# A change to a kernel

A Trainium2 kernel in Tile. Each change is traced through the code before it is run; then its result is given, and at the end why.

## The inputs

From the reference program:

~~~python
kernel_name = 'mk_metaformer_d2_conv_nchw128_e9d46f'
~~~

The reference program's inputs, by name, type and shape:

~~~text
x: float32 [4, 128, 64, 64]
L0_conv_Wq: float32 [128, 128]
L0_conv_bq: float32 [128]
L0_conv_Wk: float32 [128, 128]
L0_conv_bk: float32 [128]
L0_conv_Wv: float32 [128, 128]
L0_conv_bv: float32 [128]
L0_conv_Wo: float32 [128, 128]
L0_conv_bo: float32 [128]
L0_conv_off_dw_w: float32 [32, 1, 7, 7]
L0_conv_off_dw_b: float32 [32]
L0_conv_ln_w: float32 [32]
L0_conv_ln_b: float32 [32]
L0_conv_off_pw_w: float32 [2, 32]
L0_conv_rpe_w: float32 [128, 1, 3, 3]
L0_conv_rpe_b: float32 [128]
L0_ffn_W: float32 [128, 128]
L0_ffn_V: float32 [128, 128]
L0_ffn_gamma: float32 [128]
L0_ffn_beta: float32 [128]
L1_conv_W_in: float32 [8, 128, 512]
L1_conv_conv_w: float32 [8, 256, 4]
L1_conv_conv_b: float32 [8, 256]
L1_conv_W_xproj: float32 [8, 256, 40]
L1_conv_W_dt: float32 [8, 8, 256]
L1_conv_b_dt: float32 [8, 256]
L1_conv_A_log: float32 [8, 256, 16]
L1_conv_D_skip: float32 [8, 256]
L1_conv_W_out: float32 [8, 256, 128]
L1_conv_rms_w: float32 [8, 128]
L1_ffn_gate_w: float32 [64, 128]
L1_ffn_gate_b: float32 [64]
L1_ffn_weight1: float32 [64, 129, 512]
L1_ffn_weight2: float32 [64, 513, 128]
~~~

## The kernel

This version passes the check below. Parts that the changes do not touch are left out, as marked.

~~~python
from contextlib import ExitStack
import concourse.bass as bass
import concourse.tile as tile
from concourse import mybir
from concourse._compat import with_exitstack
from concourse.masks import make_identity
F32 = mybir.dt.float32
AF = mybir.ActivationFunctionType
ALU = mybir.AluOpType
AX = mybir.AxisListType
EXP_LN = "natural_log_exp_and_others"
PSUM = bass.MemoryType.PSUM
DRAM = bass.MemoryType.DRAM
P = 128
B = 4
H = W = 64
L = H * W
G = 4
HD = P // G
K = 7
BLK = 512
ROWS = BLK // W
NBLK = L // BLK
TC = 16
KR, KC = ROWS + K - 1, TC + K - 1
NKEY = KR * KC
CH_ROWS = (5, 5, 4)
CHK = CH_ROWS[0] * KC
NPAD = len(CH_ROWS) * CHK
DEPTH = 8
NH = 2
DI = NH * P
NS = 16
RK = 8
DC = 4
TL = 512
NCK = L // TL
E = 64
HID = 512
NHC = HID // P
RT = 128
V_BQ, V_BK, V_BV, V_BO, V_DWB, V_LNW, V_LNB, V_RPEB, V_GAMMA, V_BETA, V_GATEB, V_N = range(12)
class Ops:
    def __init__(self, nc, const):
        self.nc = nc
        self.ident = const.tile([P, P], F32, name="ident")
        make_identity(nc, self.ident)
        self.avg = const.tile([P, P], F32, name="avg")
        nc.vector.memset(self.avg, 1.0 / P)
        self.one = const.tile([P, 1], F32, name="one")
        nc.vector.memset(self.one, 1.0)
        self.eps5 = const.tile([P, 1], F32, name="eps5")
        nc.vector.memset(self.eps5, 1e-5)
        self.eps6 = const.tile([P, 1], F32, name="eps6")
        nc.vector.memset(self.eps6, 1e-6)
    def rstd(self, out, var, eps):
        self.nc.scalar.activation(out, var, AF.Ln, bias=eps)
        self.nc.scalar.activation(out, out, AF.Exp, scale=-0.5)
    def norm(self, out, x, n, avg, eps, work, psum, tag="mm"):
        nc = self.nc
        mean = psum.tile([P, n], F32, tag=tag, name="mean")
        nc.tensor.matmul(mean, avg, x, start=True, stop=True)
        xm = work.tile([P, n], F32, tag="xm", name="xm")
        nc.vector.tensor_tensor(xm, x, mean, ALU.subtract)
        sq = work.tile([P, n], F32, tag="sq", name="sq")
        nc.gpsimd.tensor_tensor(sq, xm, xm, ALU.mult)
        var = psum.tile([P, n], F32, tag=tag, name="var")
        nc.tensor.matmul(var, avg, sq, start=True, stop=True)
        r = work.tile([P, n], F32, tag="rstd", name="rstd")
# ... lines 70 to 75 left out
def rows(ap, a=ROWS):
    return ap.rearrange("p (a b) -> p a b", a=a)
def conv_layer(tc, ops, I, x1_d, wx_d, stats):
    nc = tc.nc
    with ExitStack() as ctx:
        c = ctx.enter_context(tc.tile_pool(name="l0c", bufs=1))
        big = ctx.enter_context(tc.tile_pool(name="l0big", bufs=1))
        w = ctx.enter_context(tc.tile_pool(name="l0w", bufs=2))
        ps = ctx.enter_context(tc.tile_pool(name="l0ps", bufs=3, space=PSUM))
        ps_l = ctx.enter_context(tc.tile_pool(name="l0psl", bufs=2, space=PSUM))
        ps_t = ctx.enter_context(tc.tile_pool(name="l0pst", bufs=2, space=PSUM))
        ps_a = ctx.enter_context(tc.tile_pool(name="l0psa", bufs=1, space=PSUM))
        vec = c.tile([P, V_N], F32, name="vec")
        nc.sync.dma_start(out=vec, in_=I["vec"])
        proj = c.tile([P, 5, P], F32, name="proj")
        nc.sync.dma_start(out=proj, in_=I["proj"])
        wq, wk, wv, wo, wf = (proj[:, i, :] for i in range(5))
        dww = c.tile([P, K * K], F32, name="dww")
        nc.sync.dma_start(out=dww, in_=I["dw"])
        rpe = c.tile([P, 9], F32, name="rpe")
        nc.sync.dma_start(out=rpe, in_=I["rpe"])
        offw = c.tile([P, 2, P], F32, name="offw")
        nc.sync.dma_start(out=offw, in_=I["offw"])
        mask = c.tile([P, 9, NKEY], F32, name="mask")
        nc.sync.dma_start(out=mask, in_=I["mask"])
        def col(i):
            return vec[:, i : i + 1]
        gavg = c.tile([P, P], F32, name="gavg")
# ... lines 104 to 106 left out
        rwo = c.tile([P, 9, P], F32, name="rwo")
        for t in range(9):
            nc.vector.tensor_scalar(rwo[:, t, :], wo, rpe[:, t : t + 1], None, ALU.mult)
        exps = [c.tile([P, NPAD], F32, name=f"exps{i}") for i in range(6)]
# ... lines 111 to 113 left out
        scale = HD**-0.5
        for b in range(B):
            xn = big.tile([P, H + 1, W + 1], F32, tag="xn", name="xn")
            nc.gpsimd.memset(xn[:, H, :], 0.0)
            nc.gpsimd.memset(xn[:, 0:H, W : W + 1], 0.0)
            qp = big.tile([P, H + 6, W + 6], F32, tag="qp", name="qp", bufs=2)
# ... lines 120 to 123 left out
            qt = big.tile([P, NBLK, W // TC, ROWS * TC], F32, tag="qt", name="qt")
            kt = big.tile([P, H, W], F32, tag="kt", name="kt")
            vt = big.tile([P, H, W], F32, tag="vt", name="vt")
            for i in range(NBLK):
                r = i * ROWS
                xb = w.tile([P, BLK], F32, tag="xb", name="xb")
                nc.sync.dma_start(out=xb, in_=I["x"][:, b, i * BLK : (i + 1) * BLK])
                ops.norm(xn[:, r : r + ROWS, 0:W], xb, BLK, ops.avg, ops.eps6, w, ps)
                pq = ps.tile([P, BLK], F32, tag="mm", name="pq")
# ... lines 133 to 143 left out
            for i in range(NBLK):
                r = i * ROWS
                acc = w.tile([P, BLK], F32, tag="acc", name="acc")
# ... lines 147 to 159 left out
                on = w.tile([P, BLK], F32, tag="on", name="on")
# ... lines 161 to 163 left out
                for ax in range(2):
                    po = ps.tile([P, BLK], F32, tag="mm", name="po")
                    nc.tensor.matmul(po, offw[:, ax, :], on, start=True, stop=True)
                    f = w.tile([P, BLK], F32, tag=f"frac{ax}", name="f")
# ... lines 168 to 172 left out
                for dy, eng in ((0, nc.gpsimd), (1, nc.vector)):
                    left = xn[:, r + dy : r + dy + ROWS, 0:W]
                    right = xn[:, r + dy : r + dy + ROWS, 1 : W + 1]
                    t = w.tile([P, BLK], F32, tag=f"lerp{dy}", name="t")
# ... lines 177 to 184 left out
                for wt, bias, to in ((wk, V_BK, kt), (wv, V_BV, vt)):
                    pk = ps.tile([P, BLK], F32, tag="mm", name="pk")
# ... lines 187 to 190 left out
            for i in range(NBLK):
                r = i * ROWS
                r0 = min(max(r - 3, 0), H - KR)
                sblk = w.tile([P, ROWS, W], F32, tag="sblk", name="sblk")
                for j in range(W // TC):
# ... lines 196 to 198 left out
                    vw = w.tile([P, KR, KC], F32, tag="vw", name="vw")
                    nc.gpsimd.tensor_copy(vw, vt[:, r0 : r0 + KR, c0 : c0 + KC])
                    vw = vw.rearrange("p a b -> p (a b)")
                    pv = ps_t.tile([P, 3, P], F32, tag="tr", name="pv")
                    vk = w.tile([P, 3, P], F32, tag="vk", name="vk")
# ... lines 204 to 211 left out
                    top = w.tile([P, G], F32, tag="top", name="top", bufs=3)
                    tot = w.tile([P, G], F32, tag="tot", name="tot", bufs=3)
                    pa = ps_a.tile([P, P], F32, tag="pa", name="pa")
                    for g in range(G):
                        ch = slice(g * HD, (g + 1) * HD)
                        pl = ps_l.tile([P, NKEY], F32, tag="pl", name="pl")
# ... lines 218 to 224 left out
                        lg = w.tile([P, NKEY], F32, tag="lg", name="lg")
# ... lines 226 to 242 left out
                        pt = ps_t.tile([P, 3, P], F32, tag="tr", name="pt")
# ... lines 244 to 247 left out
                        at = w.tile([P, 3, P], F32, tag="at", name="at")
# ... lines 249 to 258 left out
                    att = w.tile([P, P], F32, tag="att", name="att")
# ... lines 260 to 265 left out
                    pt = ps_t.tile([P, 3, P], F32, tag="tr", name="pt")
# ... lines 267 to 274 left out
                po = ps.tile([P, BLK], F32, tag="mm", name="po")
# ... lines 276 to 288 left out
                xr = w.tile([P, BLK], F32, tag="xb", name="xr")
                nc.sync.dma_start(out=xr, in_=I["x"][here])
                x1 = w.tile([P, BLK], F32, tag="x1", name="x1")
                nc.vector.scalar_tensor_tensor(x1, po, col(V_BO), xr, ALU.add, ALU.add)
                nc.sync.dma_start(out=x1_d[here], in_=x1)
                tn = w.tile([P, BLK], F32, tag="on", name="tn")
                ops.norm(tn, x1, BLK, ops.avg, ops.eps5, w, ps)
                pw = ps.tile([P, BLK], F32, tag="mm", name="pw")
                nc.tensor.matmul(pw, wf, tn, start=True, stop=True)
                wx = w.tile([P, BLK], F32, tag="wx", name="wx")
# ... lines 299 to 301 left out
def recurrence(tc, ops, I, stats, wx_d, x1_d, x2_d):
    nc = tc.nc
    with ExitStack() as ctx:
        c = ctx.enter_context(tc.tile_pool(name="rc", bufs=1))
        w = ctx.enter_context(tc.tile_pool(name="rw", bufs=3))
        ps = ctx.enter_context(tc.tile_pool(name="rps", bufs=2, space=PSUM))
        vt = c.tile([P, P], F32, name="vt")
        nc.sync.dma_start(out=vt, in_=I["V"])
        vec = c.tile([P, V_N], F32, name="vec")
        nc.sync.dma_start(out=vec, in_=I["vec"])
        mv = c.tile([P, 2], F32, name="mv")
        nc.vector.bn_aggr(mv, stats.rearrange("p n s -> p (n s)"))
        sc = c.tile([P, 1], F32, name="sc")
        ops.rstd(sc, mv[:, 1:2], ops.eps5)
        nc.vector.tensor_tensor(sc, sc, vec[:, V_GAMMA : V_GAMMA + 1], ALU.mult)
        sh = c.tile([P, 1], F32, name="sh")
        nc.vector.tensor_tensor(sh, mv[:, 0:1], sc, ALU.mult)
        nc.vector.tensor_tensor(sh, vec[:, V_BETA : V_BETA + 1], sh, ALU.subtract)
        y0 = c.tile([P, B], F32, name="y0")
        nc.vector.memset(y0, 0.0)
        before = y0
        for n in range(L // RT):
            here = (slice(None), slice(None), slice(n * RT, (n + 1) * RT))
            wx = w.tile([P, B, RT], F32, tag="wx", name="wx")
            nc.sync.dma_start(out=wx, in_=wx_d[here])
            x1 = w.tile([P, B, RT], F32, tag="x1", name="x1")
            nc.sync.dma_start(out=x1, in_=x1_d[here])
            nc.vector.tensor_scalar(wx, wx, sc, sh, ALU.mult, ALU.add)
            p = ps.tile([P, RT, B], F32, tag="p", name="p")
            nc.tensor.matmul(
                p, ops.ident, wx.rearrange("p b t -> p t b"), start=True, stop=False,
                skip_group_check=True,
            )
            y = w.tile([P, RT, B], F32, tag="y", name="y")
            for t in range(RT):
                nc.tensor.matmul(
                    p[:, t, :], vt, before, start=False, stop=True, skip_group_check=True
                )
                nc.scalar.activation(y[:, t, :], p[:, t, :], AF.Sigmoid)
                before = y[:, t, :]
            nc.gpsimd.tensor_tensor(x1, x1, y.rearrange("p t b -> p b t"), ALU.add)
            nc.sync.dma_start(out=x2_d[here], in_=x1)
W_MADE = NH * P
W_I, W_Z, W_X, W_DT = 0, DI, 2 * DI, 2 * DI + NH * P
W_OUT, W_GIVEN = 3 * DI + NH * P, 3 * DI + 2 * NH * P
def mamba_weights(tc, ops, I, made_d):
    nc = tc.nc
    with tc.tile_pool(name="mw", bufs=2) as w:
        skip = w.tile([P, DEPTH, NH], F32, name="skip", bufs=1)
        nc.sync.dma_start(out=skip, in_=I["m_skip"])
        for l in range(DEPTH):
            made = w.tile([P, W_MADE], F32, tag="made", name="made")
            for h in range(NH):
                nc.vector.tensor_scalar(
                    made[:, h * P : (h + 1) * P], ops.ident, skip[:, l, h : h + 1], None, ALU.mult
                )
            nc.sync.dma_start(out=made_d[l], in_=made)
class Body:
    def __init__(self, ck, l, b):
        self.ck, self.l, self.b = ck, l, b
        self.Cb = {}
def mamba(tc, ops, I, made_d, x2_d, x3_d):
    nc = tc.nc
    NSLOT = NS // 2 * NH
    NB = TL // P
    HQ = TL // 2
    with ExitStack() as ctx:
        c = ctx.enter_context(tc.tile_pool(name="mc", bufs=1))
        wp = ctx.enter_context(tc.tile_pool(name="mwp", bufs=2))
        w1 = ctx.enter_context(tc.tile_pool(name="mw1", bufs=1))
        w = ctx.enter_context(tc.tile_pool(name="mwk", bufs=2))
        dap = ctx.enter_context(tc.tile_pool(name="mda", bufs=4))
        hsp = ctx.enter_context(tc.tile_pool(name="mhs", bufs=5))
        cbp = ctx.enter_context(tc.tile_pool(name="mcb", bufs=8))
        up = ctx.enter_context(tc.tile_pool(name="mu", bufs=6))
        dr = ctx.enter_context(tc.tile_pool(name="mdr", bufs=4, space=DRAM))
        psf = ctx.enter_context(tc.tile_pool(name="mpf", bufs=2, space=PSUM))
        psx = ctx.enter_context(tc.tile_pool(name="mpx", bufs=2, space=PSUM))
        psy = ctx.enter_context(tc.tile_pool(name="mpy", bufs=1, space=PSUM))
        cb = c.tile([P, DEPTH, NH], F32, name="cb")
        nc.sync.dma_start(out=cb, in_=I["m_cb"])
        bdt = c.tile([P, DEPTH, NH], F32, name="bdt")
        nc.sync.dma_start(out=bdt, in_=I["m_bdt"])
        rmsw = c.tile([P, DEPTH], F32, name="rmsw")
        nc.sync.dma_start(out=rmsw, in_=I["m_rms"])
        A = c.tile([P, DEPTH, NH, NS], F32, name="A")
# ... lines 388 to 390 left out
        i64 = c.tile([P, 64], F32, name="i64")
        nc.vector.tensor_tensor(i64, ops.ident[:, 0:64], ops.ident[:, 64:P], ALU.add)
        taps = c.tile([P, DEPTH, NH, DC], F32, name="taps")
        nc.sync.dma_start(out=taps, in_=I["m_taps"])
        tail = c.tile([P, DEPTH, B, NH, DC - 1], F32, name="tail")
        nc.vector.memset(tail, 0.0)
        state = c.tile([P, DEPTH, B, NH, NS], F32, name="state")
        nc.vector.memset(state, 0.0)
        us = {}
        weights = {}
        def bank():
            return psf.tile([P, TL], F32, tag="f", name="f")
        def blocks(ap):
            return ap.rearrange("p (q b t) -> p b q t", q=2, b=NB)
        def load(l):
            made = wp.tile([P, W_MADE], F32, tag="made", name="made")
            nc.sync.dma_start(out=made, in_=made_d[l])
            given = wp.tile([P, W_GIVEN], F32, tag="given", name="given")
            nc.sync.dma_start(out=given, in_=I["m_given"][l])
            weights[l] = made, given
        def start_a(o):
            o.x2 = w1.tile([P, TL], F32, tag="x2", name="x2")
            nc.sync.dma_start(out=o.x2, in_=x2_d[:, o.b, o.ck * TL : (o.ck + 1) * TL])
        def start_b(o):
            mean = bank()
            nc.tensor.matmul(mean, ops.avg, o.x2, start=True, stop=True)
            o.xm = w1.tile([P, TL], F32, tag="xm", name="xm")
            nc.vector.tensor_tensor(o.xm, o.x2, mean, ALU.subtract)
        def start_c(o):
            sq = w1.tile([P, TL], F32, tag="sq", name="sq")
            nc.scalar.activation(sq, o.xm, AF.Square)
            o.var = bank()
            nc.tensor.matmul(o.var, ops.avg, sq, start=True, stop=True)
            rstd(o.var, ops.eps6)
        def start_d(o):
            us[o.b] = up.tile([P, TL], F32, tag="u", name="u")
            nc.vector.tensor_tensor(us[o.b], o.xm, o.var, ALU.mult)
        def rstd(v, eps):
            r = w1.tile([P, TL], F32, tag="r", name="r")
            nc.scalar.activation(r, v, AF.Ln, bias=eps)
            nc.scalar.activation(v, r, AF.Exp, scale=-0.5)
        def proj(o, h):
            if h == 0:
                o.made, o.given = weights[o.l]
                o.u = us[o.b]
                o.xc = w.tile([P, NH, TL], F32, tag="xc", name="xc")
                o.v = {}
            v = o.v[h] = bank()
            at = W_I + h * P
            nc.tensor.matmul(v, o.given[:, at : at + P], o.u, start=True, stop=True)
            nc.scalar.activation(
                o.xc[:, h, :], v, AF.Copy, scale=taps[:, o.l, h, DC - 1 : DC]
            )
        def tap(o, h, k):
            x, tl = o.xc[:, h, :], tail[:, o.l, o.b, h, :]
            t = taps[:, o.l, h, DC - 1 - k : DC - k]
            nc.vector.scalar_tensor_tensor(
                x[:, k:], o.v[h][:, : TL - k], t, x[:, k:], ALU.mult, ALU.add
            )
            nc.vector.scalar_tensor_tensor(
                x[:, :k], tl[:, DC - 1 - k :], t, x[:, :k], ALU.mult, ALU.add
            )
            if k == DC - 1:
                nc.vector.tensor_copy(tl, o.v[h][:, TL - k :])
        def silu(o):
            o.gate = w.tile([P, NH, TL], F32, tag="gate", name="gate")
            for h in range(NH):
                x = o.xc[:, h, :]
                nc.scalar.activation(x, x, AF.Silu, bias=cb[:, o.l, h : h + 1])
            for h in range(NH):
                pz = bank()
                at = W_Z + h * P
                nc.tensor.matmul(pz, o.given[:, at : at + P], o.u, start=True, stop=True)
                nc.scalar.activation(o.gate[:, h, :], pz, AF.Silu)
            nc.scalar.preload_act_table_set(EXP_LN)
        def xproj(o):
            pd = bank()
            for h in range(NH):
                at = W_X + h * P
                nc.tensor.matmul(
                    pd, o.given[:, at : at + P], o.xc[:, h, :], start=h == 0, stop=h == NH - 1
                )
            o.dbl = w1.tile([P, NB, 2, 64], F32, tag="dbl", name="dbl")
            nc.scalar.copy(o.dbl, blocks(pd))
            o.c_d = dr.tile([NS, TL], F32, tag="c_d", name="c_d")
            for q in range(2):
                nc.sync.dma_start(
                    out=o.c_d[:, q * HQ : (q + 1) * HQ].rearrange("s (n t) -> s n t", n=NB),
                    in_=o.dbl[RK + NS : RK + 2 * NS, :, q, :],
                )
        def give_c(o, sp):
            o.Cb[sp] = cbp.tile([P, 2, TL], F32, tag="Cb", name="Cb")
            nc.sync.dma_start(
                out=o.Cb[sp], in_=o.c_d[2 * sp : 2 * sp + 2].partition_broadcast(P)
            )
        def step_proj(o):
            o.pt = {}
            for h in range(NH):
                o.pt[h] = bank()
                at = W_DT + h * P
                nc.tensor.matmul(
                    blocks(o.pt[h]), o.given[:, at : at + P], o.dbl, start=True, stop=True
                )
        def softplus(o):
            o.dt = w.tile([P, NH, TL], F32, tag="dt", name="dt")
            e = w1.tile([P, NH, TL], F32, tag="yTs", name="e")
            lg = w1.tile([P, NH, TL], F32, tag="dtx", name="lg")
            for h in range(NH):
                nc.scalar.activation(e[:, h, :], o.pt[h], AF.Abs, bias=bdt[:, o.l, h : h + 1])
                nc.vector.tensor_scalar(
                    o.dt[:, h, :], o.pt[h], bdt[:, o.l, h : h + 1], 0.0, ALU.add, ALU.max
                )
            nc.scalar.activation(e, e, AF.Exp, scale=-1.0)
            nc.scalar.activation(lg, e, AF.Ln, bias=ops.one)
            nc.gpsimd.tensor_tensor(o.dt, o.dt, lg, ALU.add)
            nc.vector.tensor_scalar(lg, e, 1.0, 1.0, ALU.add, ALU.subtract)
            nc.gpsimd.tensor_tensor(e, e, lg, ALU.subtract)
            nc.gpsimd.tensor_tensor(o.dt, o.dt, e, ALU.add)
        def step_x(o):
            o.dtx = w1.tile([P, NH, TL], F32, tag="dtx", name="dtx")
            for h in range(NH):
                to = o.dtx[:, h, :].rearrange("p (n q t) -> p n q t", n=NB, q=2)
                nc.gpsimd.tensor_tensor(
                    to, blocks(o.dt[:, h, :]), blocks(o.xc[:, h, :]), ALU.mult
                )
        def turn(o, h):
            if h == 0:
                o.dtxT = w.tile([P, NH, NB, P], F32, tag="dtxT", name="dtxT")
            p = bank()
            for n in range(NB):
                nc.tensor.transpose(
                    p[:, n * P : (n + 1) * P],
                    o.dtx[:, h, n * P : (n + 1) * P],
                    ops.ident,
                )
            nc.scalar.copy(o.dtxT[:, h].rearrange("p n d -> p (n d)"), p)
        def turn_b(o):
            o.BT = bank()
            for n in range(NB):
                nc.tensor.transpose(
                    o.BT[:, n * P : (n + 1) * P],
                    o.dbl[:, n].rearrange("p q t -> p (q t)"),
                    ops.ident,
                )
        def diag(o, n):
            if n == 0:
                o.diag = w.tile([P, NB, NS // 2, 64, 2], F32, tag="diag", name="diag")
            for k in range(2):
                at = n * P + RK + k
                nc.vector.tensor_tensor(
                    o.diag[:, n, :, :, k],
                    o.BT[:, at : at + NS : 2].unsqueeze(2).to_broadcast([P, NS // 2, 64]),
                    i64.unsqueeze(1).to_broadcast([P, NS // 2, 64]),
                    ALU.mult,
                )
        def decay(o, j):
            sp, h = divmod(j, NH)
            if j == 0:
                o.dA = {}
            o.dA[j] = dap.tile([P, 2, TL], F32, tag="dA", name="dA")
            for k in range(2):
                s = 2 * sp + k
                nc.scalar.activation(
                    o.dA[j][:, k, :], o.dt[:, h, :], AF.Exp, scale=A[:, o.l, h, s : s + 1]
                )
        def inputs(o, j):
            sp, h = divmod(j, NH)
            if j == 0:
                o.dBx = {}
            o.dBx[j] = psx.tile([P, TL, 2], F32, tag="dBx", name="dBx")
            for n in range(NB):
                for q in range(2):
                    at = q * HQ + n * 64
                    row = slice(q * 64, (q + 1) * 64)
                    nc.tensor.matmul(
                        o.dBx[j][:, at : at + 64, :],
                        o.dtxT[row, h, n, :],
                        o.diag[row, n, sp],
                        start=True,
                        stop=True,
                    )
        def scan(o, j):
            sp, h = divmod(j, NH)
            if j == 0:
                o.hs = {}
            hs = o.hs[j] = hsp.tile([P, 2, TL], F32, tag="hs", name="hs")
            for k in range(2):
                s = 2 * sp + k
                nc.vector.tensor_tensor_scan(
                    hs[:, k, :],
                    o.dA[j][:, k, :],
                    o.dBx[j][:, :, k],
                    state[:, o.l, o.b, h, s : s + 1],
                    ALU.mult,
                    ALU.add,
                )
        def times_c(o, j):
            sp, h = divmod(j, NH)
            hs = o.hs[j]
            nc.gpsimd.tensor_copy(
                state[:, o.l, o.b, h, 2 * sp : 2 * sp + 2].unsqueeze(2), hs[:, :, TL - 1 : TL]
            )
            nc.gpsimd.tensor_tensor(hs, hs, o.Cb[sp], ALU.mult)
        def skips(o):
            o.yT = psy.tile([P, NH, NB, P], F32, tag="yT", name="yT")
            for h in range(NH):
                at = h * P
                for n in range(NB):
                    nc.tensor.matmul(
                        o.yT[:, h, n, :],
                        o.xc[:, h, n * P : (n + 1) * P],
                        o.made[:, at : at + P],
                        start=n == 0,
                        stop=True,
                        skip_group_check=True,
                    )
        def add_up(o, j):
            h = j % NH
            for k in range(2):
                for n in range(NB):
                    nc.tensor.matmul(
                        o.yT[:, h, n, :],
                        o.hs[j][:, k, n * P : (n + 1) * P],
                        ops.ident,
                        start=False,
                        stop=True,
                        is_transpose=True,
                        skip_group_check=True,
                    )
        def leave(o):
            o.yTs = w1.tile([P, NH, TL], F32, tag="yTs", name="yTs")
            for h in range(NH):
                nc.scalar.copy(o.yTs[:, h, :], o.yT[:, h].rearrange("p n d -> p (n d)"))
            o.y = w1.tile([P, NH, TL], F32, tag="y", name="y")
        def turn_back(o, h):
            p = bank()
            for n in range(NB):
                nc.tensor.transpose(p[:, n * P : (n + 1) * P], o.yTs[:, h, n * P : (n + 1) * P], ops.ident)
            nc.vector.tensor_tensor(o.y[:, h, :], p, o.gate[:, h, :], ALU.mult)
        def out_proj(o):
            po = bank()
            for h in range(NH):
                at = W_OUT + h * P
                nc.tensor.matmul(
                    po, o.given[:, at : at + P], o.y[:, h, :], start=h == 0, stop=h == NH - 1
                )
            o.sq = w1.tile([P, TL], F32, tag="sq", name="sq")
            nc.scalar.activation(o.sq, po, AF.Square)
            o.pos = w1.tile([P, TL], F32, tag="pos", name="pos")
            nc.scalar.activation(o.pos, po, AF.Copy, scale=rmsw[:, o.l : o.l + 1])
        def rms(o):
            o.pm = bank()
            nc.tensor.matmul(o.pm, ops.avg, o.sq, start=True, stop=True)
            rstd(o.pm, ops.eps5)
        def rms_u(o):
            us[o.b] = up.tile([P, TL], F32, tag="u", name="u")
            nc.vector.tensor_tensor(us[o.b], o.pos, o.pm, ALU.mult)
        def end(o):
            here = (slice(None), o.b, slice(o.ck * TL, (o.ck + 1) * TL))
            x3 = w1.tile([P, TL], F32, tag="x3", name="x3")
            nc.sync.dma_start(out=x3, in_=x2_d[here])
            nc.gpsimd.tensor_tensor(x3, x3, us[o.b], ALU.add)
            nc.sync.dma_start(out=x3_d[here], in_=x3)
        bodies = [Body(ck, l, b) for ck in range(NCK) for l in range(DEPTH) for b in range(B)]
        def get(i):
            return bodies[i] if 0 <= i < len(bodies) else None
        def front(n, j):
            if j == 0:
                proj(n, 0)
                tap(n, 0, 1)
            elif j == 1:
                tap(n, 0, 2)
                tap(n, 0, 3)
                proj(n, 1)
            elif j == 2:
                tap(n, 1, 1)
                tap(n, 1, 2)
            elif j == 3:
                tap(n, 1, 3)
            elif j == 5:
                silu(n)
            elif j == 6:
                xproj(n)
            elif j == 8:
                step_proj(n)
            elif j == 9:
                softplus(n)
            elif j == 10:
                turn_b(n)
                step_x(n)
            elif j == 12:
                turn(n, 0)
            elif j == 13:
                turn(n, 1)
            if 10 <= j <= 13:
                diag(n, j - 10)
            if 8 <= j:
                give_c(n, j - 8)
        def last(q, j):
            if j == 1:
                leave(q)
            elif j == 2:
                turn_back(q, 0)
            elif j == 4:
                turn_back(q, 1)
            elif j == 7:
                out_proj(q)
            elif j == 10:
                rms(q)
            elif j == 11:
                rms_u(q)
            elif j == 12 and q.l == DEPTH - 1:
                end(q)
        def begin(s, j):
            if j == 8:
                start_a(s)
            elif j == 13:
                start_b(s)
            elif j == 14:
                start_c(s)
            elif j == 15:
                start_d(s)
# ... lines 713 to 716 left out
        for j in range(NSLOT):
            front(bodies[0], j)
        decay(bodies[0], 0)
        decay(bodies[0], 1)
        inputs(bodies[0], 0)
        for i in range(len(bodies) + 1):
# ... lines 723 to 725 left out
            for j in range(NSLOT):
                if o is not None:
# ... lines 728 to 735 left out
                    scan(o, j)
# ... lines 737 to 746 left out
                if q is not None:
# ... lines 748 to 750 left out
                if s is not None and s.l == 0:
                    begin(s, j)
def experts(tc, ops, I, x3_d, out):
    nc = tc.nc
    NT = L // P
    with ExitStack() as ctx:
        c = ctx.enter_context(tc.tile_pool(name="ec", bufs=1))
        big = ctx.enter_context(tc.tile_pool(name="eb", bufs=1))
        w = ctx.enter_context(tc.tile_pool(name="ew", bufs=2))
        wt = ctx.enter_context(tc.tile_pool(name="ewt", bufs=4))
        ps = ctx.enter_context(tc.tile_pool(name="eps", bufs=4, space=PSUM))
        ps_t = ctx.enter_context(tc.tile_pool(name="epst", bufs=2, space=PSUM))
        gate = c.tile([P, 2, P], F32, name="gate")
        nc.sync.dma_start(out=gate, in_=I["gate"])
        vec = c.tile([P, V_N], F32, name="vec")
        nc.sync.dma_start(out=vec, in_=I["vec"])
        b1 = c.tile([P, NHC, E], F32, name="b1")
        nc.sync.dma_start(out=b1, in_=I["b1"])
        b2 = c.tile([P, E], F32, name="b2")
        nc.sync.dma_start(out=b2, in_=I["b2"])
        pooled = c.tile([P, E, B], F32, name="pooled")
        picks = [big.tile([P, L], F32, name=f"pick{i}") for i in range(B // 2)]
        for pr in range(B // 2):
            lg = big.tile([P, L], F32, tag="lg", name="lg")
            tok = [big.tile([P, NT, P], F32, tag=f"tok{i}", name="tok") for i in range(2)]
            for i in range(NBLK):
                pg = ps.tile([P, BLK], F32, tag="pg", name="pg", bufs=2)
                for k in range(2):
                    x3 = w.tile([P, BLK], F32, tag="x3", name="x3")
# ... lines 780 to 782 left out
                    t = w.tile([P, BLK], F32, tag="t", name="t")
                    ops.norm(t, x3, BLK, ops.avg, ops.eps5, w, ps, tag="mm")
                    nc.tensor.matmul(pg, gate[:, k, :], t, start=k == 0, stop=k == 1)
                    pt = ps_t.tile([P, 4, P], F32, tag="pt", name="pt")
# ... lines 787 to 792 left out
            top = w.tile([P, 8], F32, tag="top", name="top")
            nc.vector.max(out=top, in_=lg)
            neg = w.tile([P, 1], F32, tag="neg", name="neg")
            nc.vector.tensor_scalar(neg, top[:, 0:1], -1.0, None, ALU.mult)
            tot = w.tile([P, 1], F32, tag="tot", name="tot")
# ... lines 798 to 800 left out
            best = w.tile([P, 8], F32, tag="best", name="best")
            nc.vector.max(out=best, in_=lg)
            rest = big.tile([P, L], F32, tag="rest", name="rest")
            nc.vector.match_replace(out=rest, in_to_replace=best, in_values=lg, imm_value=0.0)
            nc.gpsimd.tensor_tensor(picks[pr], lg, rest, ALU.subtract)
            pk = big.tile([P, NT, P], F32, tag="pk", name="pk")
            for q in range(NT // 4):
                pt = ps_t.tile([P, 4, P], F32, tag="pt", name="pt")
# ... lines 809 to 812 left out
            for k in range(2):
                pp = ps.tile([P, E], F32, tag="mm", name="pp")
# ... lines 815 to 820 left out
        ohT = c.tile([P, B, E], F32, name="ohT")
        NE = 16
        for q in range(E // NE):
            ph = ps.tile([P, NE, NHC, B], F32, tag="mm", name="ph")
            for n in range(NE):
                e = q * NE + n
                w1 = wt.tile([P, HID], F32, tag="w1", name="w1")
# ... lines 828 to 833 left out
            hid = w.tile([P, NE, NHC, B], F32, tag="hid", name="hid")
# ... lines 835 to 842 left out
            po = ps.tile([P, NE, B], F32, tag="mm", name="po")
            for n in range(NE):
                e = q * NE + n
                w2 = wt.tile([P, NHC, P], F32, tag="w2", name="w2")
# ... lines 847 to 859 left out
        for pr in range(B // 2):
            pt = ps_t.tile([P, 4, P], F32, tag="pt", name="pt")
# ... lines 862 to 864 left out
            for k in range(2):
                b = 2 * pr + k
                oh = w.tile([P, P], F32, tag="oh", name="oh")
                nc.vector.memset(oh, 0.0)
                nc.vector.tensor_copy(oh[k * E : (k + 1) * E, :], pt[k * E : (k + 1) * E, 0, :])
                for i in range(NBLK):
                    here = (slice(None), b, slice(i * BLK, (i + 1) * BLK))
                    po = ps.tile([P, BLK], F32, tag="mm", name="po")
# ... lines 873 to 875 left out
                    x3 = w.tile([P, BLK], F32, tag="x3", name="x3")
# ... lines 877 to 880 left out
def tile_kernel(ctx: ExitStack, tc: tile.TileContext, I, out):
    nc = tc.nc
    const = ctx.enter_context(tc.tile_pool(name="const", bufs=1))
    dram = ctx.enter_context(tc.tile_pool(name="scratch", bufs=1, space=DRAM))
    nc.scalar.preload_act_table_set(EXP_LN)
    ops = Ops(nc, const)
    stats = const.tile([P, B * NBLK, 6], F32, name="stats")
    x1_d = dram.tile([P, B, L], F32, name="x1_d")
    x2_d = dram.tile([P, B, L], F32, name="x2_d")
    x3_d = dram.tile([P, B, L], F32, name="x3_d")
    wx_d = dram.tile([P, B, L], F32, name="wx_d")
    made_d = dram.tile([DEPTH, P, W_MADE], F32, name="made_d")
    mamba_weights(tc, ops, I, made_d)
    conv_layer(tc, ops, I, x1_d, wx_d, stats)
    recurrence(tc, ops, I, stats, wx_d, x1_d, x2_d)
    with tc.manual_schedule():
        mamba(tc, ops, I, made_d, x2_d, x3_d)
    experts(tc, ops, I, x3_d, out)
def attention_masks():
    import numpy as np
    def seen(first, count, window, size):
        start = min(max(first - K // 2, 0), size - window)
        q = np.arange(first, first + count)
        k = np.arange(start, start + window)
        lo = np.clip(q - K // 2, 0, size - K)[:, None]
        return (k[None] >= lo) & (k[None] < lo + K)
    r = [seen(f, ROWS, KR, H) for f in (0, ROWS, H - ROWS)]
    c = [seen(f, TC, KC, W) for f in (0, TC, W - TC)]
    m = np.stack([np.einsum("ak,bl->abkl", x, y).reshape(P, NKEY) for x in r for y in c], axis=1)
    return np.where(m, np.float32(0), np.float32(-1e30)).astype(np.float32)
def layouts(a):
    import numpy as np
    def halves(v):
        return np.moveaxis(v.reshape(DEPTH, NH, P, *v.shape[2:]), 2, 0)
# ... lines 915 to 923 left out
    vec += [np.tile(f[f"L0_conv_{n}"], G) for n in ("off_dw_b", "ln_w", "ln_b")]
    vec += [f["L0_conv_rpe_b"], f["L0_ffn_gamma"], f["L0_ffn_beta"], np.tile(f["L1_ffn_gate_b"], 2)]
    o["vec"] = np.stack(vec, axis=1)
    o["dw"] = np.tile(f["L0_conv_off_dw_w"].reshape(HD, K * K), (G, 1))
# ... lines 928 to 936 left out
    given = np.zeros((DEPTH, P, W_GIVEN), np.float32)
# ... lines 938 to 950 left out
    gate = np.zeros((P, 2, P), np.float32)
# ... lines 952 to 959 left out
def kernel(**inputs):
# ... lines 961 to 963 left out
    arrays, I = {}, {}
    for name, a in layouts(inputs).items():
        arrays[f"in_{name}_dram"] = a
        I[name] = nc.dram_tensor(f"in_{name}_dram", a.shape, F32, kind="ExternalInput").ap()
    out = nc.dram_tensor("out_dram", (P, B, L), F32, kind="ExternalOutput").ap()
# ... lines 969 to 973 left out
~~~

## The check

Each version is built for the chip and then run in the instruction-level simulator with its race detector on. The run must end, and the outputs must be finite and agree with the reference within bounds. A version can fail by a data race, a semaphore race, a deadlock, NaN or inf, wrong values, a read of memory that it has not written, or a refusal by the build. The simulator fills memory that was never written with NaN and refuses most reads of bytes that still belong to an earlier tile. Tile gives a tile its slot at its first write; tiles of one tag take their slots in the order in which the code first writes them, while other ready work may be reordered; a deadlock over slots is found when the kernel is built.

## Change 1, to the kernel above

~~~diff
--- before.py
+++ after.py
@@ -341,39 +341,27 @@
                 before = y[:, t, :]
             nc.gpsimd.tensor_tensor(x1, x1, y.rearrange("p t b -> p b t"), ALU.add)
             nc.sync.dma_start(out=x2_d[here], in_=x1)
-W_MADE = NH * P
 W_I, W_Z, W_X, W_DT = 0, DI, 2 * DI, 2 * DI + NH * P
 W_OUT, W_GIVEN = 3 * DI + NH * P, 3 * DI + 2 * NH * P
-def mamba_weights(tc, ops, I, made_d):
-    nc = tc.nc
-    with tc.tile_pool(name="mw", bufs=2) as w:
-        skip = w.tile([P, DEPTH, NH], F32, name="skip", bufs=1)
-        nc.sync.dma_start(out=skip, in_=I["m_skip"])
-        for l in range(DEPTH):
-            made = w.tile([P, W_MADE], F32, tag="made", name="made")
-            for h in range(NH):
-                nc.vector.tensor_scalar(
-                    made[:, h * P : (h + 1) * P], ops.ident, skip[:, l, h : h + 1], None, ALU.mult
-                )
-            nc.sync.dma_start(out=made_d[l], in_=made)
 class Body:
     def __init__(self, ck, l, b):
         self.ck, self.l, self.b = ck, l, b
         self.Cb = {}
-def mamba(tc, ops, I, made_d, x2_d, x3_d):
+def mamba(tc, ops, I, x2_d, x3_d):
     nc = tc.nc
     NSLOT = NS // 2 * NH
     NB = TL // P
     HQ = TL // 2
+    SP_B = NS // 2 - 1
     with ExitStack() as ctx:
         c = ctx.enter_context(tc.tile_pool(name="mc", bufs=1))
         wp = ctx.enter_context(tc.tile_pool(name="mwp", bufs=2))
         w1 = ctx.enter_context(tc.tile_pool(name="mw1", bufs=1))
         w = ctx.enter_context(tc.tile_pool(name="mwk", bufs=2))
         dap = ctx.enter_context(tc.tile_pool(name="mda", bufs=4))
-        hsp = ctx.enter_context(tc.tile_pool(name="mhs", bufs=5))
+        hsp = ctx.enter_context(tc.tile_pool(name="mhs", bufs=6))
         cbp = ctx.enter_context(tc.tile_pool(name="mcb", bufs=8))
-        up = ctx.enter_context(tc.tile_pool(name="mu", bufs=6))
+        up = ctx.enter_context(tc.tile_pool(name="mu", bufs=5))
         dr = ctx.enter_context(tc.tile_pool(name="mdr", bufs=4, space=DRAM))
         psf = ctx.enter_context(tc.tile_pool(name="mpf", bufs=2, space=PSUM))
         psx = ctx.enter_context(tc.tile_pool(name="mpx", bufs=2, space=PSUM))
@@ -392,7 +380,9 @@
         nc.vector.tensor_tensor(i64, ops.ident[:, 0:64], ops.ident[:, 64:P], ALU.add)
         taps = c.tile([P, DEPTH, NH, DC], F32, name="taps")
         nc.sync.dma_start(out=taps, in_=I["m_taps"])
-        tail = c.tile([P, DEPTH, B, NH, DC - 1], F32, name="tail")
+        skip = c.tile([P, DEPTH, NH], F32, name="skip")
+        nc.sync.dma_start(out=skip, in_=I["m_skip"])
+        tail = c.tile([P, DEPTH, B, NH, 2 * DC - 3], F32, name="tail")
         nc.vector.memset(tail, 0.0)
         state = c.tile([P, DEPTH, B, NH, NS], F32, name="state")
         nc.vector.memset(state, 0.0)
@@ -403,11 +393,9 @@
         def blocks(ap):
             return ap.rearrange("p (q b t) -> p b q t", q=2, b=NB)
         def load(l):
-            made = wp.tile([P, W_MADE], F32, tag="made", name="made")
-            nc.sync.dma_start(out=made, in_=made_d[l])
             given = wp.tile([P, W_GIVEN], F32, tag="given", name="given")
             nc.sync.dma_start(out=given, in_=I["m_given"][l])
-            weights[l] = made, given
+            weights[l] = given
         def start_a(o):
             o.x2 = w1.tile([P, TL], F32, tag="x2", name="x2")
             nc.sync.dma_start(out=o.x2, in_=x2_d[:, o.b, o.ck * TL : (o.ck + 1) * TL])
@@ -429,31 +417,45 @@
             r = w1.tile([P, TL], F32, tag="r", name="r")
             nc.scalar.activation(r, v, AF.Ln, bias=eps)
             nc.scalar.activation(v, r, AF.Exp, scale=-0.5)
+        def edge(o):
+            o.edge = w.tile([P, NH, DC - 1], F32, tag="edge", name="edge")
+            part = w.tile([P, NH, DC - 1, DC - 1], F32, tag="part", name="part")
+            for h in range(NH):
+                tl = tail[:, o.l, o.b, h, :]
+                for k in range(DC - 1):
+                    nc.gpsimd.tensor_tensor(
+                        part[:, h, k, :],
+                        tl[:, k : k + DC - 1],
+                        taps[:, o.l, h, k : k + 1].to_broadcast([P, DC - 1]),
+                        ALU.mult,
+                    )
+            nc.gpsimd.tensor_tensor(o.edge, part[:, :, 0, :], part[:, :, 1, :], ALU.add)
+            nc.gpsimd.tensor_tensor(o.edge, o.edge, part[:, :, 2, :], ALU.add)
         def proj(o, h):
             if h == 0:
-                o.made, o.given = weights[o.l]
+                o.given = weights[o.l]
                 o.u = us[o.b]
                 o.xc = w.tile([P, NH, TL], F32, tag="xc", name="xc")
                 o.v = {}
             v = o.v[h] = bank()
             at = W_I + h * P
             nc.tensor.matmul(v, o.given[:, at : at + P], o.u, start=True, stop=True)
-            nc.scalar.activation(
-                o.xc[:, h, :], v, AF.Copy, scale=taps[:, o.l, h, DC - 1 : DC]
+            t = taps[:, o.l, h, DC - 1 : DC]
+            n = DC - 1
+            nc.scalar.activation(o.xc[:, h, n:], v[:, n:], AF.Copy, scale=t)
+            for k in range(n):
+                nc.scalar.activation(
+                    o.xc[:, h, k : k + 1], v[:, k : k + 1], AF.Identity, scale=t,
+                    bias=o.edge[:, h, k : k + 1],
+                )
+            nc.scalar.copy(tail[:, o.l, o.b, h, 0:n], v[:, TL - n :])
+        def tap(o, h, k):
+            x = o.xc[:, h, k:]
+            nc.vector.scalar_tensor_tensor(
+                x, o.v[h][:, : TL - k], taps[:, o.l, h, DC - 1 - k : DC - k], x, ALU.mult, ALU.add
             )
-        def tap(o, h, k):
-            x, tl = o.xc[:, h, :], tail[:, o.l, o.b, h, :]
-            t = taps[:, o.l, h, DC - 1 - k : DC - k]
-            nc.vector.scalar_tensor_tensor(
-                x[:, k:], o.v[h][:, : TL - k], t, x[:, k:], ALU.mult, ALU.add
-            )
-            nc.vector.scalar_tensor_tensor(
-                x[:, :k], tl[:, DC - 1 - k :], t, x[:, :k], ALU.mult, ALU.add
-            )
-            if k == DC - 1:
-                nc.vector.tensor_copy(tl, o.v[h][:, TL - k :])
         def silu(o):
-            o.gate = w.tile([P, NH, TL], F32, tag="gate", name="gate")
+            o.gate = w.tile([P, NH, TL], F32, tag="gate", name="gate", bufs=3)
             for h in range(NH):
                 x = o.xc[:, h, :]
                 nc.scalar.activation(x, x, AF.Silu, bias=cb[:, o.l, h : h + 1])
@@ -463,6 +465,11 @@
                 nc.tensor.matmul(pz, o.given[:, at : at + P], o.u, start=True, stop=True)
                 nc.scalar.activation(o.gate[:, h, :], pz, AF.Silu)
             nc.scalar.preload_act_table_set(EXP_LN)
+            o.xD = w1.tile([P, NH, TL], F32, tag="xD", name="xD")
+            for h in range(NH):
+                nc.scalar.activation(
+                    o.xD[:, h, :], o.xc[:, h, :], AF.Copy, scale=skip[:, o.l, h : h + 1]
+                )
         def xproj(o):
             pd = bank()
             for h in range(NH):
@@ -472,17 +479,22 @@
                 )
             o.dbl = w1.tile([P, NB, 2, 64], F32, tag="dbl", name="dbl")
             nc.scalar.copy(o.dbl, blocks(pd))
-            o.c_d = dr.tile([NS, TL], F32, tag="c_d", name="c_d")
+            o.c_d = dr.tile([2 * NS, TL], F32, tag="c_d", name="c_d")
             for q in range(2):
                 nc.sync.dma_start(
                     out=o.c_d[:, q * HQ : (q + 1) * HQ].rearrange("s (n t) -> s n t", n=NB),
-                    in_=o.dbl[RK + NS : RK + 2 * NS, :, q, :],
+                    in_=o.dbl[RK : RK + 2 * NS, :, q, :],
                 )
         def give_c(o, sp):
             o.Cb[sp] = cbp.tile([P, 2, TL], F32, tag="Cb", name="Cb")
             nc.sync.dma_start(
-                out=o.Cb[sp], in_=o.c_d[2 * sp : 2 * sp + 2].partition_broadcast(P)
+                out=o.Cb[sp], in_=o.c_d[NS + 2 * sp : NS + 2 * sp + 2].partition_broadcast(P)
             )
+            if sp == SP_B:
+                o.Bb = w.tile([P, 2, TL], F32, tag="Bb", name="Bb")
+                nc.sync.dma_start(
+                    out=o.Bb, in_=o.c_d[2 * sp : 2 * sp + 2].partition_broadcast(P)
+                )
         def step_proj(o):
             o.pt = {}
             for h in range(NH):
@@ -494,7 +506,7 @@
         def softplus(o):
             o.dt = w.tile([P, NH, TL], F32, tag="dt", name="dt")
             e = w1.tile([P, NH, TL], F32, tag="yTs", name="e")
-            lg = w1.tile([P, NH, TL], F32, tag="dtx", name="lg")
+            lg = w1.tile([P, NH, TL], F32, tag="y", name="lg")
             for h in range(NH):
                 nc.scalar.activation(e[:, h, :], o.pt[h], AF.Abs, bias=bdt[:, o.l, h : h + 1])
                 nc.vector.tensor_scalar(
@@ -532,31 +544,35 @@
                     o.dbl[:, n].rearrange("p q t -> p (q t)"),
                     ops.ident,
                 )
-        def diag(o, n):
-            if n == 0:
-                o.diag = w.tile([P, NB, NS // 2, 64, 2], F32, tag="diag", name="diag")
+        def diag(o, n, k):
+            if n == 0 and k == 0:
+                o.diag = w.tile([P, NB, SP_B, 64, 2], F32, tag="diag", name="diag")
+            at = n * P + RK + k
+            nc.vector.tensor_tensor(
+                o.diag[:, n, :, :, k],
+                o.BT[:, at : at + 2 * SP_B : 2].unsqueeze(2).to_broadcast([P, SP_B, 64]),
+                i64.unsqueeze(1).to_broadcast([P, SP_B, 64]),
+                ALU.mult,
+            )
+        def exps(o, j):
+            sp, h = divmod(j, NH)
             for k in range(2):
-                at = n * P + RK + k
-                nc.vector.tensor_tensor(
-                    o.diag[:, n, :, :, k],
-                    o.BT[:, at : at + NS : 2].unsqueeze(2).to_broadcast([P, NS // 2, 64]),
-                    i64.unsqueeze(1).to_broadcast([P, NS // 2, 64]),
-                    ALU.mult,
+                n = 2 * sp + k
+                nc.scalar.activation(
+                    o.dA[j][:, k, :], o.dt[:, h, :], AF.Exp, scale=A[:, o.l, h, n : n + 1]
                 )
         def decay(o, j):
-            sp, h = divmod(j, NH)
             if j == 0:
-                o.dA = {}
-            o.dA[j] = dap.tile([P, 2, TL], F32, tag="dA", name="dA")
-            for k in range(2):
-                s = 2 * sp + k
-                nc.scalar.activation(
-                    o.dA[j][:, k, :], o.dt[:, h, :], AF.Exp, scale=A[:, o.l, h, s : s + 1]
-                )
+                o.dA, o.dBx, o.hs = {}, {}, {}
+            if j // NH != SP_B:
+                o.dA[j] = dap.tile([P, 2, TL], F32, tag="dA", name="dA")
+                exps(o, j)
         def inputs(o, j):
             sp, h = divmod(j, NH)
-            if j == 0:
-                o.dBx = {}
+            if sp == SP_B:
+                o.dA[j] = psx.tile([P, 2, TL], F32, tag="dBx", name="dAp")
+                exps(o, j)
+                return
             o.dBx[j] = psx.tile([P, TL, 2], F32, tag="dBx", name="dBx")
             for n in range(NB):
                 for q in range(2):
@@ -569,17 +585,29 @@
                         start=True,
                         stop=True,
                     )
+        def times_b(o, j):
+            sp, h = divmod(j, NH)
+            o.hs[j] = hsp.tile([P, 2, TL], F32, tag="hs", name="hs")
+            dtx = o.dtx[:, h, :].rearrange("p (n q t) -> p q n t", n=NB, q=2)
+            for k in range(2):
+                nc.gpsimd.tensor_tensor(
+                    o.hs[j][:, k, :].rearrange("p (q n t) -> p q n t", n=NB, q=2),
+                    o.Bb[:, k, :].rearrange("p (q n t) -> p q n t", n=NB, q=2),
+                    dtx,
+                    ALU.mult,
+                )
         def scan(o, j):
             sp, h = divmod(j, NH)
-            if j == 0:
-                o.hs = {}
-            hs = o.hs[j] = hsp.tile([P, 2, TL], F32, tag="hs", name="hs")
+            if sp == SP_B:
+                hs = o.hs[j]
+            else:
+                hs = o.hs[j] = hsp.tile([P, 2, TL], F32, tag="hs", name="hs")
             for k in range(2):
                 s = 2 * sp + k
                 nc.vector.tensor_tensor_scan(
                     hs[:, k, :],
                     o.dA[j][:, k, :],
-                    o.dBx[j][:, :, k],
+                    hs[:, k, :] if sp == SP_B else o.dBx[j][:, :, k],
                     state[:, o.l, o.b, h, s : s + 1],
                     ALU.mult,
                     ALU.add,
@@ -594,14 +622,14 @@
         def skips(o):
             o.yT = psy.tile([P, NH, NB, P], F32, tag="yT", name="yT")
             for h in range(NH):
-                at = h * P
                 for n in range(NB):
                     nc.tensor.matmul(
                         o.yT[:, h, n, :],
-                        o.xc[:, h, n * P : (n + 1) * P],
-                        o.made[:, at : at + P],
+                        o.xD[:, h, n * P : (n + 1) * P],
+                        ops.ident,
                         start=n == 0,
                         stop=True,
+                        is_transpose=True,
                         skip_group_check=True,
                     )
         def add_up(o, j):
@@ -657,49 +685,51 @@
         def front(n, j):
             if j == 0:
                 proj(n, 0)
+            elif j == 1:
                 tap(n, 0, 1)
-            elif j == 1:
+            elif j == 2:
                 tap(n, 0, 2)
+            elif j == 3:
                 tap(n, 0, 3)
                 proj(n, 1)
-            elif j == 2:
+            elif j == 4:
                 tap(n, 1, 1)
                 tap(n, 1, 2)
-            elif j == 3:
+            elif j == 5:
                 tap(n, 1, 3)
-            elif j == 5:
+            elif j == 6:
                 silu(n)
-            elif j == 6:
+            elif j == 7:
                 xproj(n)
-            elif j == 8:
+            elif j == 9:
                 step_proj(n)
-            elif j == 9:
+            elif j == 10:
                 softplus(n)
-            elif j == 10:
                 turn_b(n)
+            elif j == 12:
                 step_x(n)
-            elif j == 12:
+            elif j == 14:
                 turn(n, 0)
-            elif j == 13:
                 turn(n, 1)
-            if 10 <= j <= 13:
-                diag(n, j - 10)
+            if 11 <= j <= 14:
+                diag(n, j - 11, 0)
+                diag(n, j - 11, 1)
             if 8 <= j:
                 give_c(n, j - 8)
         def last(q, j):
             if j == 1:
                 leave(q)
-            elif j == 2:
+            elif j == 7:
                 turn_back(q, 0)
-            elif j == 4:
+            elif j == 8:
                 turn_back(q, 1)
-            elif j == 7:
+            elif j == 11:
                 out_proj(q)
-            elif j == 10:
+            elif j == 15:
                 rms(q)
-            elif j == 11:
+            elif j == NSLOT:
                 rms_u(q)
-            elif j == 12 and q.l == DEPTH - 1:
+            elif j == NSLOT + 1 and q.l == DEPTH - 1:
                 end(q)
         def begin(s, j):
             if j == 8:
@@ -714,12 +744,14 @@
         for s in bodies[0:2]:
             for j in range(NSLOT):
                 begin(s, j)
+        edge(bodies[0])
         for j in range(NSLOT):
             front(bodies[0], j)
+        edge(bodies[1])
         decay(bodies[0], 0)
         decay(bodies[0], 1)
         inputs(bodies[0], 0)
-        for i in range(len(bodies) + 1):
+        for i in range(len(bodies) + 2):
             o, n, q, s = get(i), get(i + 1), get(i - 1), get(i + 2)
             if o is not None and o.b == 1 and i + 3 < len(bodies):
                 load((o.l + 1) % DEPTH)
@@ -733,6 +765,8 @@
                         inputs(o, j + 1)
                     elif n is not None:
                         inputs(n, 0)
+                    if (j + 3) // NH == SP_B:
+                        times_b(o, j + 3)
                     scan(o, j)
                     times_c(o, j)
                     if j == 2:
@@ -744,12 +778,17 @@
                         add_up(o, j - 2)
                 if q is not None and j < 2:
                     add_up(q, NSLOT - 2 + j)
+                if j < 2 and get(i - 2) is not None:
+                    last(get(i - 2), NSLOT + j)
                 if q is not None:
                     last(q, j)
                 if n is not None:
                     front(n, j)
-                if s is not None and s.l == 0:
-                    begin(s, j)
+                if s is not None:
+                    if s.l == 0:
+                        begin(s, j)
+                    if j == 14:
+                        edge(s)
 def experts(tc, ops, I, x3_d, out):
     nc = tc.nc
     NT = L // P
@@ -889,12 +928,10 @@
     x2_d = dram.tile([P, B, L], F32, name="x2_d")
     x3_d = dram.tile([P, B, L], F32, name="x3_d")
     wx_d = dram.tile([P, B, L], F32, name="wx_d")
-    made_d = dram.tile([DEPTH, P, W_MADE], F32, name="made_d")
-    mamba_weights(tc, ops, I, made_d)
     conv_layer(tc, ops, I, x1_d, wx_d, stats)
     recurrence(tc, ops, I, stats, wx_d, x1_d, x2_d)
     with tc.manual_schedule():
-        mamba(tc, ops, I, made_d, x2_d, x3_d)
+        mamba(tc, ops, I, x2_d, x3_d)
     experts(tc, ops, I, x3_d, out)
 def attention_masks():
     import numpy as np
~~~

### Trace

1. The diff in order.
   - `mamba_weights`, `made_d` and `W_MADE` go.
   - `hsp` goes 5→6, `up` 6→5. `SP_B` = 7 is added.
   - `skip` is a const tile, and `tail` grows to 5 columns.
   - `load` keeps only `given`. New `edge` uses tags `edge` and `part`. `proj` and `tap` are rewritten. `gate` gets bufs=3, and `xD` is new in `w1`.
   - `c_d` has 32 rows. `Bb` is new in `w`. `lg` in `softplus` moves from tag `dtx` to `y`.
   - `diag` shrinks to 7 pairs. `decay`/`inputs` put `dA` for j=14,15 into the PSUM tag `dBx`. `times_b` fills `hs`, and `scan` runs in place for these.
   - `skips` transposes `xD`. The slots of `front` and `last` move, and the loop runs to `len(bodies) + 2`.

2. Edge and convolution. With DC = 4, `tail` has 2·4−3 = 5 columns. `tl[:, k : k + 3]` for k=0,1,2 covers 0:3, 1:4 and 2:5. Columns 3 and 4 stay at the memset zero, since `nc.scalar.copy(tail[..., 0:n], ...)` writes only 0:3. For output column 0: tl0·t0+tl1·t1+tl2·t2, the old sum; column 2: tl2·t0 only. `proj` adds it as the bias for columns 0..2. `edge(bodies[0])` and `edge(bodies[1])` run before the loop, and `edge(s)` at slot 14 serves body i+2. GpSimd touches SBUF only, which is legal.

3. Does the B path get legal and written operands? `c_d` rows 0:16 are B and 16:32 are C; `give_c` reads `NS + 2 * sp` for C, and for sp=7 rows 14:16 for B. `(j + 3) // NH == SP_B` holds at j=11 and 12, so hs14 and hs15 exist before their scans. `inputs(o,14)` runs at slot 13 and writes [P,2,512] fp32, two banks, from ScalarE. The scan then has one PSUM tensor (`dA`) and one SBUF tensor (`hs`), within VectorE's limit of one PSUM tensor input. Output and second input are the same bytes in the same order, so in place is sound.

4. Tag `hs`, 6 buffers. First writes run ...9,10,14,11,15,12,13,0',1'. Hs14 is last read by `add_up(q, 14)` at slot 0' and hs15 at slot 1'. At slot 13 the live tiles are 11,12,13,14,15: five. It fits. Tag `dBx` (2 buffers): tile j+1 is written at slot j while tile j is read. It closes.

5. Bank tag `f`, 2 buffers.
   - v0 lives slots 0–3. v1 starts after `tap(n, 0, 3)`.
   - pt0, pt1 live slots 9–10, then BT slots 10–14.
   - po at 11, mean at 13 and the two `turn` banks at 14 are each emptied at once, beside BT.
   - var lives slots 14–15 and pm from slot 15 to slot 0'.

   Never more than two are live. The passing code already took both `turn` banks while BT was held, so the free slot is given, not a strict rotation.

6. Weights and u. `given` for layer l+1 is loaded at i=4m+1. The last reader of the slot's old layer is `out_proj` of body 4m−1 at i=4m, slot 11: earlier. `rms_u(i-2)` at slot 0 of iteration i serves body i+2, whose `proj` is at i+1. About two or three u tiles are live, and five suffice. `end` at slot 1 reads `us[b]` before `start_d` replaces it at slot 15.

7. Space, as it is near the limit of about 208 KiB.
   - c 7136, wp 10240, w1 seven 2048-byte tags and four of 4096, 30720.
   - w: xc 8192, gate 12288, dt 8192, dtxT 8192, diag 28672, Bb 8192, edge and part 256, together 73984.
   - dap 16384, hs 24576, Cb 32768, up 10240, const about 1888.

   The sum is 207936, about 4,900 below the limit. It fits. The psx, psf and psy pools still make 4+2+2 = 8 banks.

8. The single-buffer tags of `w1` under the new slots: is any tile still to be read when the next is written? Tag `yTs`: `leave` at slot 1, last read at slot 8, `e` at slot 10: closed. Tag `xD`: written at slot 6 of iteration i, read by `skips` about slot 2 of the next: closed. Tag `dtx`: `times_b` reads it at slots 11 and 12, the slot-12 one ahead of `step_x(n)` in the code: closed.

9. Tag `y`: `turn_back(q, 0)` first writes `o.y` at slot 7, and `out_proj(q)` reads it at slot 11. `softplus(n)` writes `lg`, now tag `y`, at slot 10. So Ln on ScalarE must wait for matmuls written one slot later. On PE, what stands before them is `turn_b`, `inputs(o,12)` and `add_up(o,9)`, none needing `lg`. Separate queues might get through this one; a strictly global order would not.

10. Tag `sq`: `out_proj(q)` now writes `o.sq = w1.tile([P, TL], F32, tag="sq", ...)` at slot 11, and `rms(q)` reads it at slot 15 through `nc.tensor.matmul(o.pm, ops.avg, o.sq, ...)`. Between them, at slot 14, `start_c(s)` takes `sq = w1.tile(... tag="sq")` when `s.l == 0`. Before the change the slots were 7 and 10, both ahead of 14.
    - i=0: q is None, no conflict.
    - i=1: q = body 0, s = body 3, with l=0. Slot 11 puts body 0's squares in the sole `sq` buffer. At slot 14 the Square of body 3 needs that buffer, held until the `rms(bodies[0])` matmul.
    - Middle: i=30, s = body 32 (l=0 of chunk 1), q = body 29: the same.
    - Last iterations: s is None, no conflict.

11. Can PE reach the `rms` matmul first? `start_c` also writes `nc.tensor.matmul(o.var, ops.avg, sq, ...)`, earlier on the in-order PE queue and waiting for the new `sq`. The cycle is: Square of body 3 → release of body 0's `sq` → pm matmul → PE order behind the var matmul → Square of body 3. Letting ready work move does not open it: var and pm share tag `f`, and var is first written before pm. ScalarE is also stuck behind the waiting Square. Nothing printed breaks the loop.

12. Weighing: arithmetic, banks, SBUF space and the scan operands hold. The `sq` cycle is certain on every schedule from i=1, and the `y` reuse may be met even earlier with the same kind of failure. A deadlock over slots is found at build, ahead of any values. The forecast is a deadlock.

Verdict before the run: it deadlocks (chance of passing: 4 in 100).

### Result

The version deadlocked.

~~~text
DeadlockException: Deadlock detected!
Tile sq_25113 (needed by I-25114, InstActivation from kernel.py::409) is waiting for a slot of tag 'sq' (without tag= or offset=, a tile's tag is its name) of pool 'mw1' (bufs=1); all of that tag's slots are held by sq_25013.
If the tiles on a line above must be live at the same time, raise bufs= for their tag or give some of them another tag.
  line 1006, in kernel: with tile.TileContext(nc) as tc:
~~~

## Trying a fix

Steps 10 and 11 of the trace found this fault. The waiting `sq_25113`, needed by an InstActivation, is the Square in `start_c`; the holder `sq_25013` is the tile of `out_proj`, kept until the matmul in `rms`. Pool `mw1` has one buffer for `sq`.

~~~diff
--- before.py
+++ after.py
@@ -406,5 +406,5 @@
             nc.vector.tensor_tensor(o.xm, o.x2, mean, ALU.subtract)
         def start_c(o):
-            sq = w1.tile([P, TL], F32, tag="sq", name="sq")
+            sq = w1.tile([P, TL], F32, tag="x2", name="sq")
             nc.scalar.activation(sq, o.xm, AF.Square)
             o.var = bank()
~~~

The Square of `start_c` now takes the buffer of `x2`, whose last reader is the subtract at slot 13, and its matmul frees it long before the next `start_a` at slot 8. No byte is added. The `y` reuse at slots 10 and 11 stays: the `out_proj` matmuls do not depend on `lg`, and `sq_25013` received its slot, which suggests that queue order passes. A hidden value or space fault is the remaining risk; passing is likely. Chance of passing: 86 in 100.

The patched version passed the check.

The run confirms that the patch cures the deadlock and that the `y` reuse passes the check as it stands; the patched version was not run on a chip. Both squares keep their slots. The patch adds one order: the next `start_a` load now also waits for the `o.var` matmul, where the subtract used to free `x2`. A separate one-buffer tag of 2048 bytes would also fit in the about 4,900 left.

## Why change 1 failed

Tile releases a tile only after all its accesses, and a tag with one buffer gives nothing to a second writer before that. If the second writer's own consumer must stand ahead of the releasing read on the same engine, be it by the engine's queue or by the slot order of another tag, the two wait for each other. Here the consumer is the `o.var` matmul and the releasing read is the `o.pm` matmul, both on TensorE. Before the change `out_proj` and `rms` stood at slots 7 and 10, so the squares had been read before `start_c` at slot 14.

On a chip. The build stops while the instructions are being ordered, so no program exists and nothing reaches a chip.

The trace in hindsight. The forecast of a deadlock was right, and steps 10 and 11 decided it.

Step 9 left open whether `lg` on tag `y` at slot 10, ahead of `out_proj` at slot 11, also jams. The patched version keeps that reuse and passes, so it does not: the TensorE work in between needs no `lg`. That also settles the hedge in step 12 that this reuse "may be met even earlier".

The sums of steps 4 and 7 hold on a recount of their figures: five live `hs` tiles at slot 13, and 207936 bytes, about 4,900 under the limit of about 208 KiB. The patch adds no tile bytes.

To carry over. When stages of a software pipeline are moved to other slots, list for every tag each tile's first-write and last-read slot, including writers in another body's stage, and check whether a new writer now comes while all of the tag's buffers are held; with bufs=1 one held tile is enough. It deadlocks if the releasing read, or work that this read needs, must come after that writer or after work that depends on it, be it by an engine's queue, by data or by the slot order of another tag. If the read depends on none of these, as with `lg` on tag `y`, the writer only waits.
